# A change to a kernel

A Trainium2 kernel in Tile for eight cores. Each change is traced through the code before it is run; then its result is given, and at the end why.

## The inputs

From the reference program:

~~~python
kernel_name = 'mk_adaln_ffn_d2_seqx_r4_91ae7b'
~~~

The reference program's inputs, by name, type and shape, before any split over the cores:

~~~text
x: bfloat16 [32, 64, 1024]
cond_128: bfloat16 [32, 128]
fside_S_0: bfloat16 [64]
L0_cond_weight: bfloat16 [64, 16, 9]
L0_cond_c_weight: bfloat16 [64, 128]
L0_ffn_W: bfloat16 [1024, 1024]
L0_ffn_b: bfloat16 [1024]
L0_ffn_A: bfloat16 [64, 1024]
L0_ffn_B: bfloat16 [1024, 64]
L0_ffn_gate_w: bfloat16 [4, 1024]
L0_ffn_gate_b: bfloat16 [4]
L1_cond_W0: bfloat16 [128, 128]
L1_cond_b0: bfloat16 [128]
L1_cond_W1: bfloat16 [128, 128]
L1_cond_b1: bfloat16 [128]
L1_cond_W2: bfloat16 [128, 8]
L1_cond_b2: bfloat16 [8]
L1_cond_weight: bfloat16 [8, 64, 64, 1]
L1_cond_bias_k: bfloat16 [8, 64]
L1_ffn_W_base: bfloat16 [1024, 1024]
L1_ffn_b_base: bfloat16 [1024]
L1_ffn_W_router: bfloat16 [8, 1024]
L1_ffn_b_router: bfloat16 [8]
L1_ffn_lora_A: bfloat16 [8, 1024, 16]
L1_ffn_lora_B: bfloat16 [8, 16, 1024]
~~~

## The kernel

This version passes the check below.

~~~python
from concourse import bass, mybir
from concourse.libnrt import (
    PhysicalAddress,
    get_dma_mask_from_physical,
    logical_to_physical_core_id,
)
from concourse.masks import make_identity
BF = mybir.dt.bfloat16
F32 = mybir.dt.float32
ALU = mybir.AluOpType
AF = mybir.ActivationFunctionType
ET = mybir.EngineType
AX = mybir.AxisListType
RANKS = ("core_a", "core_b", "hbm")
GROUP = [list(range(8))]
PIECES = [(0, 0, 2), (0, 2, 4), (0, 4, 6), (0, 6, 8), (1, 0, 2), (1, 2, 4), (1, 4, 6), (1, 6, 8)]
STORES = [(0, 0), (0, 1), (1, 0), (0, 2), (1, 1), (2, 0), (1, 2), (2, 1), (3, 0), (2, 2), (4, 0), (3, 1), (3, 2), (5, 0),
          (4, 1), (4, 2), (6, 0), (5, 1), (7, 0), (6, 1), (7, 1)]
SPLIT = [[(1, 4), (4, 8)]] * 5 + [[(1, 8)]] * 3
FIRST = [sum(len(x) for x in SPLIT[:p]) for p in range(9)]
E0 = 512 + 72
E1 = 512 + 136
def input_shard_spec():
    return {
        "x": (RANKS, None, None),
        "cond_128": (RANKS, None),
        "L0_ffn_W": (RANKS, None),
        "L0_ffn_b": (RANKS,),
        "L0_ffn_A": (RANKS, None),
        "L0_ffn_gate_w": (("core_a", "core_b"), None),
        "L0_ffn_B": (RANKS, None),
        "L1_ffn_W_base": (RANKS, None),
        "L1_ffn_lora_A": (RANKS, None, None),
        "L1_ffn_W_router": (RANKS, None),
    }
def kernel(tc, ins, outs):
    nc = tc.nc
    pid = nc.sync.partition_id()
    with (
        tc.sbuf_pool(name="sb", bufs=1) as sb,
        tc.psum_pool(name="acc", bufs=4) as pacc,
        tc.psum_pool(name="cv", bufs=2) as pcv,
        tc.psum_pool(name="sm", bufs=2) as psm,
        tc.manual_schedule(engines={ET.PE, ET.SP, ET.Activation, ET.DVE, ET.Pool}),
    ):
        def T(shape, dt, name):
            return sb.tile(shape, dt, name=name)
        X = T([128, 2, 1032], BF, "X")
        edge = T([128, 8, 16], BF, "edge")
        elast = T([16, 16, 4], BF, "elast")
        XT = T([128, 2, 8, 8, 16], BF, "XT")
        XK = T([128, 2, 8, 130], BF, "XK")
        w0s = T([128, 1024], BF, "w0s")
        w1s = T([128, 1024], BF, "w1s")
        cw = T([64, 144], BF, "cw")
        cwt = T([128, 128], BF, "cwt")
        cwp = T([128, 24, 16], BF, "cwp")
        vecs = T([128, 128], BF, "vecs")
        bvec = T([128, 128], BF, "bvec")
        bk = T([128, 64], BF, "bk")
        fs = T([1, 64], BF, "fs")
        AG = T([128, 1024], BF, "AG")
        Bs = T([128, 128], BF, "Bs")
        gb = T([128, 4], BF, "gb")
        hh1 = T([128, 128], BF, "hh1")
        att = T([128, 8, 64], BF, "att")
        ums = [T([128, 128], BF, f"um{t}") for t in range(2)]
        br = T([128, 8], BF, "br")
        b2 = T([4, 8], BF, "b2")
        m0 = T([128, 128], BF, "m0")
        m1 = T([128, 128], BF, "m1")
        m2 = T([128, 8], BF, "m2")
        wk = T([128, 4, 64], BF, "wk")
        lAs = T([128, 8, 16], BF, "lAs")
        Wrs = T([128, 8], BF, "Wrs")
        lB = T([128, 1024], BF, "lB")
        wkc = T([128, 4, 64], BF, "wkc")
        bb = T([128, 1024], BF, "bb")
        mine0 = [T([128, 512], BF, "mine00"), T([128, E0], BF, "mine01")]
        mine1 = [T([128, E1], BF, "mine10"), T([128, 512], BF, "mine11")]
        mineB = T([128, 128], BF, "mineB")
        evB = T([128, 8, 128], BF, "evB")
        ev0 = [T([128, 8, 512], BF, "ev00"), T([128, 8, E0], BF, "ev01")]
        ev1 = [T([128, 8, E1], BF, "ev10"), T([128, 8, 512], BF, "ev11")]
        h0T = [T([128, 8, 128], BF, f"h0T{t}") for t in range(2)]
        h1T = [T([128, 8, 128], BF, f"h1T{t}") for t in range(2)]
        x1 = [T([128, 1024], BF, f"x1{t}") for t in range(2)]
        x1b = [T([128, 1024], F32, f"x1b{t}") for t in range(2)]
        own = [T([128, 128 * (r1 - r0)], BF, f"own{i}") for i, (t, r0, r1) in enumerate(PIECES)]
        gats = [[T([128, hi - lo, 128 * (r1 - r0)], BF, f"gat{i}{lo}") for lo, hi in SPLIT[i]] for i, (t, r0, r1) in enumerate(PIECES)]
        xv = ins["x"].rearrange("(t b) c l -> t (b c) l", b=2)
        warm = T([128, 512], BF, "warm")
        nc.vector.memset(warm[:], 0.0)
        for z in (cwp[:], edge[:], X[:, :, 0:4], AG[:], vecs[:], mineB[64:128, :], cwt[64:128, :], Bs[:, 64:128], bvec[:], gb[:], br[:], bk[:]):
            nc.vector.memset(z, 0.0)
        def row(name):
            return ins[name][:].unsqueeze(0)
        nc.sync.dma_start(out=w0s[:], in_=ins["L0_ffn_W"][:, :])
        nc.sync.dma_start(out=cw[:], in_=ins["L0_cond_weight"].rearrange("o i k -> o (i k)"))
        nc.sync.dma_start(out=X[:, 0, 4:1028], in_=xv[0, :, :])
        nc.sync.dma_start(out=X[:, 1, 4:1028], in_=xv[1, :, :])
        nc.sync.dma_start(out=elast[:], in_=ins["x"].rearrange("n (g c) l -> (n g) c l", g=4)[:, :, 1020:1024])
        nc.sync.dma_start(out=Bs[:, 0:64], in_=ins["L0_ffn_B"][:, :])
        nc.sync.dma_start(out=AG[0:8, :], in_=ins["L0_ffn_A"][:, :])
        nc.sync.dma_start(out=cwt[0:64, :], in_=ins["L0_cond_c_weight"][:, :])
        nc.sync.dma_start(out=bvec[0:1, :], in_=row("L1_cond_b0"))
        nc.sync.dma_start(out=bvec[1:2, :], in_=row("L1_cond_b1"))
        nc.sync.dma_start(out=m0[:], in_=ins["L1_cond_W0"][:, :])
        nc.sync.dma_start(out=w1s[:], in_=ins["L1_ffn_W_base"][:, :])
        nc.sync.dma_start(out=lAs[:], in_=ins["L1_ffn_lora_A"].rearrange("e (p j) r -> p (e j) r", j=8))
        nc.sync.dma_start(out=Wrs[:], in_=ins["L1_ffn_W_router"].rearrange("e (p j) -> p (e j)", j=8))
        nc.sync.dma_start(out=gb[0:1, :], in_=row("L0_ffn_gate_b"))
        nc.sync.dma_start(out=bk[::16, :], in_=ins["L1_cond_bias_k"][:, :])
        ident = T([128, 128], BF, "ident")
        make_identity(nc, ident[:])
        ones = T([128, 128], BF, "ones")
        nc.vector.memset(ones[:], 1.0)
        gsc = T([1, 8], F32, "gsc")
        nc.scalar.activation(gsc[:], ones[0:1, 0:8], AF.Gelu)
        onef = T([128, 8], F32, "onef")
        nc.vector.memset(onef[:], 1.0)
        BD = T([128, 2, 128], BF, "BD")
        uT = T([128, 2, 128], BF, "uT")
        ki = T([128, 8], F32, "ki")
        I2 = T([128, 64], BF, "I2")
        shared = [evB[:], *[e[:] for e in ev0], *[e[:] for e in ev1], *[g[:] for gg in gats for g in gg]]
        with tc.collective(replica_groups=GROUP, shared_outs=shared, sems=6 + FIRST[-1]) as cc:
            sems = cc.sems
            sent = sems[-1]
            def share(dst, src, sem):
                inc = cc.remote_dma_broadcast_einops(dst[:], src[:], remote_sem=sem, local_sem=sent, repeat="R p f -> S p R f")
                cc.wait_inc(sem, inc, acquire=[dst[:]])
            rot = [0]
            def sm(shape, dt):
                rot[0] += 1
                return psm.tile(shape, dt, name="sm") if rot[0] % 2 else pcv.tile(shape, dt, name="cv")
            def acc1(shape=(128, 512)):
                return pacc.tile(list(shape), F32, name="acc")
            wps = psm.tile([128, 512], F32, name="sm")
            nc.gpsimd.dma_start(out=vecs[0:4, :], in_=ins["cond_128"][:, :])
            nc.gpsimd.dma_start(out=AG[8:9, :], in_=ins["L0_ffn_gate_w"][:, :])
            nc.gpsimd.dma_start(out=fs[:], in_=row("fside_S_0"))
            nc.gpsimd.dma_start(out=mineB[64:65, :], in_=row("L0_ffn_b"))
            def keep_warm(n):
                for _ in range(n):
                    nc.tensor.matmul(wps[:], lhsT=warm[:, 0:128], rhs=warm[:], start=True, stop=True)
            def flip(dst, src, n):
                nc.tensor.matmul(dst, lhsT=src, rhs=ident[:, 0:n], start=True, stop=True)
            def wtrans(src, dst, i, strided, eng):
                pt = sm([128, 4, 128], BF)
                for j in range(4):
                    jj = 4 * i + j
                    nc.tensor.transpose(pt[:, j, :], src[:, jj::8] if strided else src[:, jj * 128:(jj + 1) * 128], ident[:])
                eng(out=dst[i][:, 0:512], in_=pt[:].rearrange("p j o -> p (j o)"))
            def by_position(t):
                for h, eng in ((0, nc.vector.tensor_copy), (1, nc.scalar.copy)):
                    pt = pacc.tile([128, 4, 128], BF, name="acc")
                    for k in range(4):
                        p = 4 * h + k
                        nc.tensor.transpose(pt[:, k, :], X[:, t, p:p + 1024:8], ident[:])
                    eng(out=XT[:, t, :, 4 * h:4 * h + 4, :].rearrange("i k p c -> i p k c"), in_=pt[:].rearrange("i p (k c) -> i p k c", c=16))
            def by_block(t):
                for h, eng in ((0, nc.vector.tensor_copy), (1, nc.scalar.copy)):
                    pt = sm([128, 4, 128], BF)
                    for g in range(4):
                        nc.tensor.transpose(pt[:, g, :], XT[:, t, 4 * h + g, :, :].rearrange("i p c -> i (p c)"), ident[:])
                    eng(out=XK[:, t, 4 * h:4 * h + 4, 0:128], in_=pt[:])
            def conv_mm(t, q):
                ps = acc1((128, 4, 128))
                for k in range(8):
                    b, g = divmod(k, 4)
                    for i in range(2):
                        nc.tensor.matmul(
                            ps[:, :, b * 64 + g * 16:b * 64 + g * 16 + 16],
                            lhsT=XK[:, t, k, i:i + 128],
                            rhs=TW[:, i, 4 * q:4 * q + 4, 16 * g:16 * g + 16], start=(i == 0), stop=(i == 1))
                return ps
            def conv_ev(t, q, ps):
                nc.vector.tensor_tensor(
                    out=h0T[t][:, 4 * q:4 * q + 4, :], in0=ps[:],
                    in1=ctx[:, t * 128:(t + 1) * 128].unsqueeze(1).to_broadcast([128, 4, 128]), op=ALU.add)
            def ffn0_route(t, between=None):
                ps = psm.tile([128, 8, 9], F32, name="sm")
                for j in range(8):
                    nc.tensor.matmul(ps[:], lhsT=h0T[t][:, j, :], rhs=ev0[1][:, :, 512 + 9 * j:521 + 9 * j], start=(j == 0), stop=(j == 7))
                    if j == 0:
                        nc.tensor.matmul(ps[:, 0::2, 8], lhsT=ones[:], rhs=gb[:], start=False, stop=False)
                if between:
                    between()
                sc = T([128, 4], F32, f"sc{t}")
                M = T([128, 3], F32, f"M{t}")
                um = ums[t]
                nc.scalar.copy(out=um[:, 0:8], in_=ps[:, 0, 0:8])
                nc.vector.tensor_tensor_scan(out=sc[:], data0=onef[:, 0:4], data1=ps[:, 0::2, 8], initial=-3e38,
                                             op0=ALU.mult, op1=ALU.max)
                nc.vector.tensor_scalar(out=M[:], in0=sc[:, 0:3], scalar1=sc[:, 3:4], scalar2=None, op0=ALU.is_lt)
                for k, (a, b) in enumerate(((8, 16), (16, 32), (32, 64))):
                    nc.scalar.mul(out=um[:, a:b].rearrange("p (r i) -> p r i", i=8), in_=ps[:, a // 8:b // 8, 0:8], mul=M[:, k:k + 1])
                return um
            def ffn0_main(t, lo, hi, acc, hs=(0, 1)):
                for h in hs:
                    for j in range(lo, hi):
                        nc.tensor.matmul(acc[h][:], lhsT=h0T[t][:, j, :],
                                         rhs=ev0[j // 4][:, 4 * h:4 * h + 4, (j % 4) * 128:(j % 4) * 128 + 128],
                                         start=(j == 0), stop=False)
            def ffn0_u(t, um):
                pt = psm.tile([128, 128], BF, name="sm")
                nc.tensor.transpose(pt[:], um[:], ident[:])
                nc.scalar.copy(out=uT[:, t, :], in_=pt[:])
            def ffn0_fin(t, acc, hs=(0, 1)):
                for h in hs:
                    nc.tensor.matmul(acc[h][:], lhsT=uT[0:65, t, :], rhs=evB[0:65, 4 * h:4 * h + 4, :], start=False, stop=True)
            def ffn0_out(t, acc, hs=(0, 1)):
                for h in hs:
                    sl = slice(512 * h, 512 * h + 512)
                    nc.vector.tensor_tensor(out=x1[t][:, sl], in0=acc[h][:], in1=X[:, t, 4 + 512 * h:516 + 512 * h], op=ALU.add)
            def x1_bias(t):
                for h in range(2):
                    sl = slice(512 * h, 512 * h + 512)
                    nc.gpsimd.tensor_tensor(out=x1b[t][:, sl], in0=x1[t][:, sl], in1=bb[:, sl], op=ALU.add)
            def cond1(t):
                for q in range(2):
                    ps = pcv.tile([128, 4, 128], F32, name="cv")
                    for jq in range(4):
                        j = 4 * q + jq
                        nc.tensor.matmul(ps[:, jq, :], lhsT=x1[t][:, j::8], rhs=BD[:, t, :], start=True, stop=True)
                    nc.vector.tensor_tensor(
                        out=h1T[t][:, 4 * q:4 * q + 4, :], in0=ps[:],
                        in1=agb[:, t * 128:(t + 1) * 128].unsqueeze(1).to_broadcast([128, 4, 128]), op=ALU.add)
            def ffn1_route(t):
                ps = psm.tile([128, 8, 17], F32, name="sm")
                for j in range(8):
                    nc.tensor.matmul(ps[:], lhsT=h1T[t][:, j, :], rhs=ev1[0][:, :, 512 + 17 * j:529 + 17 * j], start=(j == 0), stop=(j == 7))
                    if j == 0:
                        nc.tensor.matmul(ps[:, :, 16], lhsT=ones[:], rhs=br[:], start=False, stop=False)
                zs = T([128, 8], F32, f"zs{t}")
                cs = T([128, 8], F32, f"cs{t}")
                tk = T([128, 8], F32, f"tk{t}")
                tau = T([128, 1], F32, f"tau{t}")
                wt = T([128, 8], F32, f"wt{t}")
                hg = T([128, 128], BF, f"hg{t}")
                nc.vector.max(out=zs[:], in_=ps[:, :, 16])
                nc.vector.tensor_tensor_scan(out=cs[:], data0=onef[:], data1=zs[:], initial=-1.0, op0=ALU.mult, op1=ALU.add)
                nc.vector.tensor_tensor_reduce(out=tk[:], in0=cs[:], in1=ki[:], scale=1.0, scalar=-3e38,
                                               op0=ALU.mult, op1=ALU.max, accum_out=tau[:])
                nc.vector.tensor_scalar(out=wt[:], in0=ps[:, :, 16], scalar1=tau[:], scalar2=0.0, op0=ALU.subtract, op1=ALU.max)
                nc.vector.tensor_tensor(out=hg[:].rearrange("p (e r) -> p e r", e=8), in0=ps[:, :, 0:16],
                                        in1=wt[:].unsqueeze(2).to_broadcast([128, 8, 16]), op=ALU.mult)
                return hg
            def hg_t(t, hg):
                hgT = T([128, 128], BF, f"hgT{t}")
                pt = psm.tile([128, 128], BF, name="sm")
                nc.tensor.transpose(pt[:], hg[:], ident[:])
                nc.scalar.copy(out=hgT[:], in_=pt[:])
                return hgT
            def ffn1_mm(p, lo, hi, acc):
                t, r0, r1 = PIECES[p]
                for j in range(lo, hi):
                    nc.tensor.matmul(acc[:, 0:(r1 - r0) * 128], lhsT=h1T[t][:, j, :],
                                     rhs=ev1[j // 4][:, r0:r1, (j % 4) * 128:(j % 4) * 128 + 128],
                                     start=(j == 0), stop=False)
            def ffn1_fin(p, acc, hgT):
                t, r0, r1 = PIECES[p]
                sl = slice(128 * r0, 128 * r1)
                n = (r1 - r0) * 128
                nc.tensor.matmul(acc[:, 0:n], lhsT=hgT[:], rhs=lB[:, sl], start=False, stop=True)
                nc.vector.tensor_tensor(out=own[p][:], in0=acc[:, 0:n], in1=x1b[t][:, sl], op=ALU.add)
                gather(p)
            def gather(p):
                for arm in tc.SwitchCoreId([ET.Pool]):
                    me = arm.logical % 8
                    phys = [logical_to_physical_core_id(arm.logical - me + r, arm.node_id_4, trn_type="TRN2") for r in range(8)]
                    masks = [get_dma_mask_from_physical(c, phys[0]) for c in phys]
                    pa = PhysicalAddress.from_phys(phys[0])
                    for i, (lo, hi) in enumerate(SPLIT[p]):
                        sem = sems[5 + FIRST[p] + i]
                        if lo <= me < hi:
                            cc.remote_dma(gats[p][i][:, me - lo, :], own[p][:], remote_sem=sem, pid=pa.pnc, routing_id=pa.rid,
                                          dma_engine_mask=masks[me], local_sem=sent)
                            if p == len(PIECES) - 1:
                                cc.wait_inc(sent, 5 * nc.gpsimd.remote_dma_broadcast_local_sem_inc + len(PIECES) * masks[me].bit_count(),
                                            acquire_for_writing=[z[:] for z in (mineB, *mine0, *mine1, *own)], block_collective=True)
                    if me == 0 and p == len(PIECES) - 1:
                        for q in range(len(PIECES)):
                            for i, (lo, hi) in enumerate(SPLIT[q]):
                                cc.wait_inc(sems[5 + FIRST[q] + i], sum(m.bit_count() for m in masks[lo:hi]), acquire=[gats[q][i][:]], block_collective=True)
                        cc.wait_inc(sent, 5 * nc.gpsimd.remote_dma_broadcast_local_sem_inc, block_collective=True,
                                    acquire_for_writing=[z[:] for z in (mineB, *mine0, *mine1)])
            def load_last(h):
                sl = slice(512 * h, 512 * h + 512)
                nc.gpsimd.dma_start(out=bb[:, sl], in_=row("L1_ffn_b_base")[:, sl].to_broadcast([128, 512]))
                nc.gpsimd.dma_start(out=lB[:, sl], in_=ins["L1_ffn_lora_B"].rearrange("e r o -> (e r) o")[:, sl])
            keep_warm(5)
            TW = T([128, 2, 8, 64], BF, "TW")
            def bands(i):
                pt = sm([128, 8, 64], F32)
                for q in range(8):
                    flip(pt[:, q, :], cwp[:, 7 + 8 * i - q:15 + 8 * i - q, :].rearrange("o p c -> o (p c)"), 64)
                nc.scalar.copy(out=TW[:, i, :, :], in_=pt[:])
            nc.vector.tensor_copy(out=cwp[0:64, 7:16, :], in_=cw[:].rearrange("o (i k) -> o k i", k=9))
            wtrans(w0s, mine0, 0, True, nc.vector.tensor_copy)
            share(ev0[0], mine0[0], sems[0])
            bands(0)
            bands(1)
            nc.gpsimd.dma_start(out=m1[:], in_=ins["L1_cond_W1"][:, :])
            nc.gpsimd.dma_start(out=m2[:], in_=ins["L1_cond_W2"][:, :])
            nc.gpsimd.dma_start(out=b2[:], in_=row("L1_cond_b2").to_broadcast([4, 8]))
            for z in (hh1, att):
                nc.gpsimd.memset(z[:], 0.0)
            for um in ums:
                nc.gpsimd.memset(um[:, 64:128], 0.0)
                nc.gpsimd.memset(um[:, 64:65], 1.0)
            by_position(0)
            nc.vector.tensor_copy(out=edge[0:16, 0:4, :], in_=elast[:].rearrange("r c p -> r p c"))
            by_position(1)
            cwT = T([128, 64], BF, "cwT")
            cT = T([128, 4], BF, "cT")
            pt = sm([128, 512], F32)
            flip(pt[:, 128:256], Bs[:], 128)
            flip(pt[:, 16:80], cwt[:], 64)
            flip(pt[:, 80:84], vecs[:], 4)
            flip(pt[:, 0:16], edge[:].rearrange("r p c -> r (p c)"), 16)
            pa = acc1((128, 8, 9))
            for j in range(4):
                flip(pa[:, j, :], AG[:, j::8], 9)
            nc.vector.tensor_copy(out=cwT[:], in_=pt[:, 16:80])
            nc.vector.tensor_copy(out=cT[:], in_=pt[:, 80:84])
            nc.vector.tensor_copy(out=XK[:, :, :, 128], in_=pt[:, 0:16].rearrange("p (t k) -> p t k", t=2))
            nc.scalar.copy(out=mineB[0:64, :], in_=pt[0:64, 128:256])
            by_block(0)
            for j in range(4, 8):
                flip(pa[:, j, :], AG[:, j::8], 9)
            cp = T([128, 4, 64], BF, "cp")
            nc.vector.tensor_tensor(out=cp[:], in0=cwT[:].unsqueeze(1).to_broadcast([128, 4, 64]),
                                    in1=cT[:].unsqueeze(2).to_broadcast([128, 4, 64]), op=ALU.mult)
            nc.vector.tensor_tensor(out=cp[0:1, :, :], in0=cp[0:1, :, :], in1=fs[:].unsqueeze(1).to_broadcast([1, 4, 64]), op=ALU.add)
            by_block(1)
            pw = pacc.tile([128, 4, 128], BF, name="acc")
            for j in range(4):
                nc.tensor.transpose(pw[:, j, :], w0s[:, j + 4::8], ident[:])
            c00 = conv_mm(0, 0)
            ctx = T([128, 256], F32, "ctx")
            pc = sm([128, 4, 64], F32)
            nc.tensor.matmul(pc[:], lhsT=ones[:], rhs=cp[:], start=True, stop=True)
            nc.vector.tensor_copy(out=ctx[:], in_=pc[:].rearrange("p n o -> p (n o)"))
            nc.scalar.copy(out=mine0[1][:, 0:512], in_=pw[:].rearrange("p j o -> p (j o)"))
            nc.scalar.copy(out=mine0[1][:, 512:584], in_=pa[:].rearrange("p j r -> p (j r)"))
            share(ev0[1], mine0[1], sems[1])
            share(evB, mineB, sems[4])
            nc.gpsimd.dma_start(out=wk[:], in_=ins["L1_cond_weight"].rearrange("(j a) o i u -> (a o) j (i u)", a=2))
            nc.gpsimd.dma_start(out=br[0:1, :], in_=row("L1_ffn_b_router"))
            c01 = conv_mm(0, 1)
            conv_ev(0, 0, c00)
            conv_ev(0, 1, c01)
            c10 = conv_mm(1, 0)
            conv_ev(1, 0, c10)
            ml = mine1[0][:, 512:648].rearrange("p (j f) -> p j f", f=17)
            nc.gpsimd.tensor_copy(out=ml[:, :, 0:16], in_=lAs[:])
            nc.gpsimd.tensor_copy(out=ml[:, :, 16], in_=Wrs[:])
            c11 = conv_mm(1, 1)
            conv_ev(1, 1, c11)
            pt = sm([128, 2], F32)
            flip(pt[:], bvec[:], 2)
            bT = T([128, 2], F32, "bT")
            nc.scalar.copy(out=bT[:], in_=pt[:])
            ph = sm([128, 4], F32)
            nc.tensor.matmul(ph[:], lhsT=m0[:], rhs=cT[:], start=True, stop=True)
            hh0 = T([128, 4], BF, "hh0")
            nc.scalar.activation(hh0[:], ph[:], AF.Gelu, bias=bT[:, 0:1])
            a0 = [acc1(), acc1()]
            ffn0_main(0, 0, 1, a0, (0,))
            wtrans(w1s, mine1, 0, True, nc.scalar.copy)
            share(ev1[0], mine1[0], sems[2])
            ffn0_main(0, 0, 1, a0, (1,))
            wtrans(w1s, mine1, 1, True, nc.vector.tensor_copy)
            nc.vector.tensor_tensor(out=I2[:], in0=ident[:, 0:64], in1=ident[:, 64:128], op=ALU.add)
            ph = sm([128, 4], F32)
            nc.tensor.matmul(ph[:], lhsT=m1[:], rhs=hh0[:], start=True, stop=True)
            nc.scalar.activation(hh1[:, 0:4], ph[:], AF.Gelu, bias=bT[:, 1:2])
            load_last(0)
            nc.gpsimd.memset(BD[:], 0.0)
            for k in range(8):
                nc.gpsimd.memset(ki[:, k:k + 1], 1.0 / (k + 1))
            nc.gpsimd.tensor_copy(out=wkc[:], in_=wk[:])
            share(ev1[1], mine1[1], sems[3])
            load_last(1)
            ffn0_main(0, 1, 3, a0)
            pl = sm([128, 8], F32)
            nc.tensor.matmul(pl[:], lhsT=hh1[:], rhs=m2[:], start=True, stop=True)
            lg = T([4, 8], F32, "lg")
            nc.vector.tensor_tensor(out=lg[:], in0=pl[0:4, :], in1=b2[:], op=ALU.add)
            nmx = T([4, 1], F32, "nmx")
            nc.vector.tensor_reduce(out=nmx[:], in_=lg[:], axis=AX.X, op=ALU.max, negate=True)
            ex = T([4, 8], F32, "ex")
            sm_ = T([4, 1], F32, "sm_")
            nc.scalar.activation(ex[:], lg[:], AF.Exp, bias=nmx[:], accum_out=sm_[:])
            rc = T([4, 1], F32, "rc")
            nc.vector.reciprocal(out=rc[:], in_=sm_[:])
            nc.vector.tensor_scalar(out=att[0:4, :, :], in0=ex[:].unsqueeze(2).to_broadcast([4, 8, 64]), scalar1=rc[:], scalar2=None, op0=ALU.mult)
            ffn0_main(0, 3, 4, a0)
            a1 = [acc1(), acc1()]
            ffn0_main(1, 0, 2, a1)
            attP = T([128, 16], BF, "attP")
            attT = T([128, 4], BF, "attT")
            def att_transposed():
                pa = sm([128, 20], F32)
                for j in range(4):
                    nc.tensor.matmul(pa[:, 4 * j:4 * j + 4], lhsT=att[:, 2 * j:2 * j + 2, :].rearrange("n a o -> n (a o)"),
                                     rhs=ident[:, 0:4], start=True, stop=True)
                nc.tensor.matmul(pa[:, 16:20], lhsT=att[:].rearrange("n k o -> n (k o)")[:, ::4], rhs=ident[:, 0:4], start=True, stop=True)
                nc.scalar.copy(out=attP[:], in_=pa[:, 0:16])
                nc.scalar.copy(out=attT[:], in_=pa[:, 16:20])
            um0 = ffn0_route(0, att_transposed)
            D = T([128, 4, 4, 64], BF, "D")
            nc.vector.tensor_tensor(out=D[:], in0=wkc[:].unsqueeze(2).to_broadcast([128, 4, 4, 64]),
                                    in1=attP[:].rearrange("p (j n) -> p j n", n=4).unsqueeze(3).to_broadcast([128, 4, 4, 64]), op=ALU.mult)
            bp = T([128, 4, 64], BF, "bp")
            nc.vector.tensor_tensor(out=bp[:], in0=bk[:].unsqueeze(1).to_broadcast([128, 4, 64]),
                                    in1=attT[:].unsqueeze(2).to_broadcast([128, 4, 64]), op=ALU.mult)
            ffn0_main(0, 4, 7, a0)
            ffn0_u(0, um0)
            ffn0_main(0, 7, 8, a0)
            ffn0_fin(0, a0, (0,))
            ffn0_out(0, a0, (0,))
            pg = sm([128, 2, 64], F32)
            for t in range(2):
                for j in range(4):
                    nc.tensor.matmul(pg[:, t, :], lhsT=D[:, j, 2 * t:2 * t + 2, :].rearrange("p b i -> p (b i)"),
                                     rhs=I2[:], start=(j == 0), stop=(j == 3))
            nc.scalar.copy(out=BD[0:64, :, 0:64], in_=pg[0:64, :, :])
            nc.scalar.copy(out=BD[64:128, :, 64:128], in_=pg[64:128, :, :])
            ffn0_fin(0, a0, (1,))
            ffn0_out(0, a0, (1,))
            pb = sm([128, 256], F32)
            nc.tensor.matmul(pb[:], lhsT=ones[:], rhs=bp[:], start=True, stop=True)
            agb = T([128, 256], F32, "agb")
            nc.scalar.copy(out=agb[:], in_=pb[:])
            um1 = ffn0_route(1)
            ffn0_main(1, 2, 3, a1)
            cond1(0)
            x1_bias(0)
            ffn0_main(1, 3, 5, a1)
            hg0 = ffn1_route(0)
            ffn0_main(1, 5, 7, a1)
            ffn0_u(1, um1)
            b0 = acc1()
            ffn1_mm(0, 0, 4, b0)
            hgT0 = hg_t(0, hg0)
            ffn0_main(1, 7, 8, a1, (0,))
            ffn0_fin(1, a1, (0,))
            ffn0_out(1, a1, (0,))
            ffn1_mm(0, 4, 8, b0)
            ffn1_fin(0, b0, hgT0)
            ffn0_main(1, 7, 8, a1, (1,))
            ffn0_fin(1, a1, (1,))
            ffn0_out(1, a1, (1,))
            x1_bias(1)
            b1 = acc1()
            ffn1_mm(1, 0, 8, b1)
            ffn1_fin(1, b1, hgT0)
            cond1(1)
            b2_ = acc1()
            ffn1_mm(2, 0, 8, b2_)
            ffn1_fin(2, b2_, hgT0)
            hg1 = ffn1_route(1)
            b2_ = acc1()
            ffn1_mm(3, 0, 8, b2_)
            ffn1_fin(3, b2_, hgT0)
            b3 = acc1()
            ffn1_mm(4, 0, 4, b3)
            hgT1 = hg_t(1, hg1)
            ffn1_mm(4, 4, 8, b3)
            ffn1_fin(4, b3, hgT1)
            for p in (5, 6, 7):
                b = acc1()
                ffn1_mm(p, 0, 8, b)
                ffn1_fin(p, b, hgT1)
            cc.settled(sems[5:])
            ov = outs[0].rearrange("(R t b) c l -> t (b c) R l", R=8, t=2)
            with tc.If(pid == 0):
                for p, k in STORES:
                    t, r0, r1 = PIECES[p]
                    lo, hi = (0, 1) if k == 0 else SPLIT[p][k - 1]
                    src = own[p][:].unsqueeze(1) if k == 0 else gats[p][k - 1][:]
                    nc.sync.dma_start(out=ov[t, :, lo:hi, 128 * r0:128 * r1], in_=src)
~~~

## The check

Each version is built for the chip and then run in the instruction-level simulator with its race detector on. The run must end, and the outputs must be finite and agree with the reference within bounds. A version can fail by a data race, a semaphore race, a deadlock, NaN or inf, wrong values, a read of memory that it has not written, or a refusal by the build. The simulator fills memory that was never written with NaN and refuses most reads of bytes that still belong to an earlier tile. Tile gives a tile its slot at its first write; tiles of one tag take their slots in the order in which the code first writes them, while other ready work may be reordered; a deadlock over slots is found when the kernel is built. The race detector takes semaphore waits and drains, with what follows from them, as order. Queue order serves between TensorE's matmuls and transposes, except in the row-tile case below; on another engine it does not order a compute instruction's write after an earlier compute instruction's read, whatever the distance. It also counts as data races, when nothing orders them, two engines on one PSUM bank and 32-partition quadrant, reads included; two matmuls from different row tiles of one tiling mode into one bank and quadrant; and two Pool instructions in which different Q7 cores both read or both write the same 16 partitions, the cores being counted from each operand's start partition. A wait on an engine's compute instruction covers its earlier compute instructions. Most reads of SBUF or PSUM bytes last written under another tensor's name are refused, padding included.

## Change 1, to the kernel above

~~~diff
--- before.py
+++ after.py
@@ -59,7 +59,8 @@
         bvec = T([128, 128], BF, "bvec")
         bk = T([128, 64], BF, "bk")
         fs = T([1, 64], BF, "fs")
-        AG = T([128, 1024], BF, "AG")
+        AG = T([9, 1024], BF, "AG")
+        AGd = T([128, 8, 128], BF, "AGd")
         Bs = T([128, 128], BF, "Bs")
         gb = T([128, 4], BF, "gb")
         hh1 = T([128, 128], BF, "hh1")
@@ -91,17 +92,21 @@
         xv = ins["x"].rearrange("(t b) c l -> t (b c) l", b=2)
         warm = T([128, 512], BF, "warm")
         nc.vector.memset(warm[:], 0.0)
-        for z in (cwp[:], edge[:], X[:, :, 0:4], AG[:], vecs[:], mineB[64:128, :], cwt[64:128, :], Bs[:, 64:128], bvec[:], gb[:], br[:], bk[:]):
+        for z in (cwp[:], edge[:], X[:, :, 0:4], vecs[:], mineB[64:128, :], cwt[64:128, :], Bs[:, 64:128], bvec[:], gb[:], br[:], bk[:], AGd[:], hh1[:], att[:]):
             nc.vector.memset(z, 0.0)
+        for um in ums:
+            nc.vector.memset(um[:, 64:128], 0.0)
+            nc.vector.memset(um[:, 64:65], 1.0)
         def row(name):
             return ins[name][:].unsqueeze(0)
-        nc.sync.dma_start(out=w0s[:], in_=ins["L0_ffn_W"][:, :])
-        nc.sync.dma_start(out=cw[:], in_=ins["L0_cond_weight"].rearrange("o i k -> o (i k)"))
+        nc.scalar.dma_start(out=cw[:], in_=ins["L0_cond_weight"].rearrange("o i k -> o (i k)"))
+        for r in (slice(0, 64), slice(64, 128)):
+            nc.sync.dma_start(out=w0s[r, :], in_=ins["L0_ffn_W"][r, :])
         nc.sync.dma_start(out=X[:, 0, 4:1028], in_=xv[0, :, :])
         nc.sync.dma_start(out=X[:, 1, 4:1028], in_=xv[1, :, :])
+        nc.sync.dma_start(out=AG[0:8, :], in_=ins["L0_ffn_A"][:, :])
         nc.sync.dma_start(out=elast[:], in_=ins["x"].rearrange("n (g c) l -> (n g) c l", g=4)[:, :, 1020:1024])
         nc.sync.dma_start(out=Bs[:, 0:64], in_=ins["L0_ffn_B"][:, :])
-        nc.sync.dma_start(out=AG[0:8, :], in_=ins["L0_ffn_A"][:, :])
         nc.sync.dma_start(out=cwt[0:64, :], in_=ins["L0_cond_c_weight"][:, :])
         nc.sync.dma_start(out=bvec[0:1, :], in_=row("L1_cond_b0"))
         nc.sync.dma_start(out=bvec[1:2, :], in_=row("L1_cond_b1"))
@@ -298,18 +303,20 @@
                     flip(pt[:, q, :], cwp[:, 7 + 8 * i - q:15 + 8 * i - q, :].rearrange("o p c -> o (p c)"), 64)
                 nc.scalar.copy(out=TW[:, i, :, :], in_=pt[:])
             nc.vector.tensor_copy(out=cwp[0:64, 7:16, :], in_=cw[:].rearrange("o (i k) -> o k i", k=9))
-            wtrans(w0s, mine0, 0, True, nc.vector.tensor_copy)
+            pt0 = psm.tile([128, 4, 128], BF, name="sm")
+            def w0_rows(r):
+                for j in range(4):
+                    nc.tensor.transpose(pt0[:, j, r], w0s[r, j::8], ident[r, r])
+            w0_rows(slice(0, 64))
+            bands(0)
+            w0_rows(slice(64, 128))
+            nc.vector.tensor_copy(out=mine0[0][:], in_=pt0[:].rearrange("p j o -> p (j o)"))
             share(ev0[0], mine0[0], sems[0])
-            bands(0)
             bands(1)
+            nc.gpsimd.tensor_copy(out=AGd[0:9, :, :], in_=AG[:].rearrange("r (p j) -> r j p", j=8))
             nc.gpsimd.dma_start(out=m1[:], in_=ins["L1_cond_W1"][:, :])
             nc.gpsimd.dma_start(out=m2[:], in_=ins["L1_cond_W2"][:, :])
             nc.gpsimd.dma_start(out=b2[:], in_=row("L1_cond_b2").to_broadcast([4, 8]))
-            for z in (hh1, att):
-                nc.gpsimd.memset(z[:], 0.0)
-            for um in ums:
-                nc.gpsimd.memset(um[:, 64:128], 0.0)
-                nc.gpsimd.memset(um[:, 64:65], 1.0)
             by_position(0)
             nc.vector.tensor_copy(out=edge[0:16, 0:4, :], in_=elast[:].rearrange("r c p -> r p c"))
             by_position(1)
@@ -320,16 +327,11 @@
             flip(pt[:, 16:80], cwt[:], 64)
             flip(pt[:, 80:84], vecs[:], 4)
             flip(pt[:, 0:16], edge[:].rearrange("r p c -> r (p c)"), 16)
-            pa = acc1((128, 8, 9))
-            for j in range(4):
-                flip(pa[:, j, :], AG[:, j::8], 9)
             nc.vector.tensor_copy(out=cwT[:], in_=pt[:, 16:80])
             nc.vector.tensor_copy(out=cT[:], in_=pt[:, 80:84])
             nc.vector.tensor_copy(out=XK[:, :, :, 128], in_=pt[:, 0:16].rearrange("p (t k) -> p t k", t=2))
             nc.scalar.copy(out=mineB[0:64, :], in_=pt[0:64, 128:256])
             by_block(0)
-            for j in range(4, 8):
-                flip(pa[:, j, :], AG[:, j::8], 9)
             cp = T([128, 4, 64], BF, "cp")
             nc.vector.tensor_tensor(out=cp[:], in0=cwT[:].unsqueeze(1).to_broadcast([128, 4, 64]),
                                     in1=cT[:].unsqueeze(2).to_broadcast([128, 4, 64]), op=ALU.mult)
@@ -338,6 +340,9 @@
             pw = pacc.tile([128, 4, 128], BF, name="acc")
             for j in range(4):
                 nc.tensor.transpose(pw[:, j, :], w0s[:, j + 4::8], ident[:])
+            pa = acc1((128, 8, 9))
+            for j in range(8):
+                flip(pa[:, j, :], AGd[:, j, :], 9)
             c00 = conv_mm(0, 0)
             ctx = T([128, 256], F32, "ctx")
             pc = sm([128, 4, 64], F32)
~~~

### Trace

1. The hunks, in order.
- `AG` shrinks to `[9, 1024]`. A new `AGd` `[128, 8, 128]` bf16 adds 2048 bytes per partition.
- The Vector memset list drops `AG[:]` and gains `AGd[:]`, `hh1[:]`, `att[:]`. The `ums` memsets move from Pool to Vector.
- `cw` loads from the Activation queue. `w0s` loads as rows 0:64 and 64:128. `AG[0:8]` loads earlier.
- `wtrans(w0s, mine0, 0, ...)` becomes `pt0` (tag `sm`), filled by two `w0_rows` calls with `bands(0)` between them. A Pool copy fills `AGd[0:9]`.
- The eight `AG` flips become `AGd` flips into `pa` (tag `acc`), now after `pw`.

2. Space. The large items per partition are `gats` 28672, `ev1` 18560, `ev0` 17536, `x1b` 8192, and `h0T`, `h1T`, `x1`, `own`, `XT`, `XK`, `X` at about 4 KiB each. With the small tiles the sum is near 140 KB against about 208 KiB usable, so another 2048 bytes fits.

3. Who writes `AGd` before PE reads all 128 partitions? Vector memsets it whole, then `nc.gpsimd.tensor_copy(out=AGd[0:9, :, :], ...)` overwrites nine partitions. It reads `AG[0:9]`, and rows 0:8 and row 8 both come from DMAs under the name `AG`. Tile tracks these overlaps and supplies the waits. Both operands are SBUF starting at partition 0, legal for Pool.

4. Index values. `"r (p j) -> r j p"` with j=8 puts `AG[r, 8p+j]` at `AGd[r, j, p]`. The old flip took `AG[:, j::8]`, whose column p is 8p+j. For j=0, p=1 both give column 8; for j=7, p=127 both give 1023. Rows 9 to 127 are zero, so `ident[:, 0:9]` yields the same `[128, 9]` block.

5. Moved memsets. `hh1[:, 0:4]` is later written by Scalar, `att[0:4]` by Vector, `um[:, 0:64]` by Scalar. The one-column memset at 64:65 still follows the wider zero memset in code. Each zero write precedes its consumers, and Tile orders the overlapping writes. No removed Pool line carried a collective wait.

6. Tag `acc`, 4 slots. `by_position(0)` and `by_position(1)` take four. Then come `pw`, `pa`, `c00`, `c01`; each position tile was read by its copy earlier in the code. `c10` needs the slot of `pw`, read by `nc.scalar.copy(out=mine0[1][:, 0:512], ...)` earlier, and `c11` needs that of `pa`, read on the next line. No cycle.

7. Tags `sm` and `cv`. `pt0` bypasses `sm()`, so `rot` is one lower from here on. `wps` holds one `sm` slot until `keep_warm(5)` ends, and `pt0` takes the other. `bands(0)` has `rot`=1 and takes `sm`, the slot freed by `wps`; `bands(1)` takes `cv`. The mixed `pt` (`rot`=3) takes `sm` after the Vector copy of `pt0`. `by_block` uses 4 to 7, `pc` 8, `bvec` 9, `ph` 10, the two `wtrans` 11 and 12, `ph` 13, `pl` 14.

8. A middle case: `att_transposed` now gets `rot`=15, tag `sm`, while the route tile `ps` is live. That is two `sm` tiles in two slots, and earlier holders 11 and 13 have been read. `ffn0_u` then needs one of these two slots; the last reads of `att_transposed`'s tile are its `nc.scalar.copy` lines and those of `ps` the `nc.scalar.mul` lines, all before it. `pg` is 16 on `cv`, `pb` is 17 on `sm`, and `cond1` takes the slots of `pl` and `pg`. Every release precedes its need in code, so there is no deadlock.

9. Values in `pt0`. For r = 0:64, `transpose(pt0[:, j, r], w0s[r, j::8], ident[r, r])` has a `[64, 128]` input and a `[128, 64]` output. For r = 64:128 it fills the other 64 columns, and `ident[64:128, 64:128]` is an identity on the same partitions. Offsets are 256j and 256j+128 bytes, runs are 64 bf16, so each pair fills an aligned word. Nothing accumulates, so cleared written-bits do no harm. The numbers equal those of the old `wtrans`.

10. Which part of the array does each transpose use? The first four read SBUF partitions 0 to 63 (K=64, start 0); the last four read 64 to 127 (K=64, start 64). The Trainium skill's TensorE page ties the row tile to the operands' start partition. These are therefore row tiles 0 and 64 of one 64-row mode. Both write PSUM partitions 0 to 127 of the single 2 KiB bank of `pt0`, so all four quadrants are shared.

11. Is there a wait between the two groups? The Trainium skill's PSUM page says that row tiles of one mode writing one bank and quadrant collide and that software must synchronise them. Tile gives two TensorE instructions queue order only. The second group waits for the second `w0s` DMA, which depends on no transpose of the first group. The Vector read of `pt0` comes only after both groups. No semaphore or drain orders group one before group two.

12. Does `bands(0)` order them? It puts eight `flip` matmuls with K=128 between the groups. Those are another tiling mode, so queue order might hold from group one to them and from them to group two, and the pair would be ordered through them. The check takes waits and drains "with what follows from them", and excepts row tiles from queue order. Whether full-array matmuls carry the order across is not settled by a printed line. Their own waits (for `cwp` and the slot of `wps`) name nothing in group one. Judged as a pair, the accesses are unordered.

13. The other new accesses. `cw` on the Activation queue is a plain HWDGE load, consumed by the Vector copy into `cwp` under Tile's wait. The split `w0s` loads write disjoint rows; the `pw` transposes over all of `w0s` need both. `share(ev0[0], mine0[0], sems[0])` still follows the complete write of `mine0[0]`, and the sequence of shares is unchanged.

14. Weighing. Space, slots, values, initialisation and the collective all close. What remains is `pt0`: two row tiles of one mode writing one bank and all its quadrants, separated only by queue order and eight full-array matmuls. If that intermediate order counts, the version passes; otherwise a data race on `pt0` is met first. The forecast is the data race, with real doubt from step 12.

Verdict before the run: it fails with a data race (chance of passing: 42 in 100).

### Result

The version failed with a data race.

~~~text
concourse.bass_interp.WorkerRaceCondition: Worker process crashed during simulation: 1 (exit code 1), 2 (exit code 1), 3 (exit code 1), 4 (exit code 1), 5 (exit code 1), 6 (exit code 1), 7 (exit code 1), 8 (exit code 1)
Worker 1 raised bass_rust.PsumBankConflict: PSUM bank conflict (core 0): PE WRITE(sm_249) and the earlier PE WRITE(sm_249) both use PSUM bank 7, partitions 0-31, and nothing orders them: the earlier instruction is PE instruction #18 and engine PE is only synchronized with PE instructions through #10. PSUM collision: two Tensor Engine matmuls from different row tiles (stationary operands at SBUF partitions 0 and 64, tiling mode 64x128) write the same PSUM bank quadrant (partitions 0-127 and 0-127) without ordering. The PE array runs different row tiles of one tiling mode concurrently; on trn2 t [cut]
Prior Instruction I-253 :  PE Matmult out=[dt.bfloat16@sm_249_set+384:[[512, 128], [1, 64]]] in=[dt.bfloat16@ident_219_set:[[128, 64], [1, 64]], dt.bfloat16@w0s_115_set+3:[[1024, 64], [8, 128]]] start_tensor_calc=True stop_tensor_calc=True is_transpose=True tile_size=(64, 128) tile_position=(0, 0) ldweights=False  layer=timed_kernel
Current Instruction I-264 :  PE Matmult out=[dt.bfloat16@sm_249_set+64:[[512, 128], [1, 64]]] in=[dt.bfloat16@ident_219_set+8256:[[128, 64], [1, 64]], dt.bfloat16@w0s_115_set+65536:[[1024, 64], [8, 128]]] start_tensor_calc=True stop_tensor_calc=True is_transpose=True tile_size=(64, 128) tile_position=(64, 0) ldweights=False  layer=timed_kernel
Prior Instruction Traceback:
File "kernel.py", line 310, in kernel
w0_rows(slice(0, 64))
File "kernel.py", line 309, in w0_rows
nc.tensor.transpose(pt0[:, j, r], w0s[r, j::8], ident[r, r])
~~~

## Trying a fix

Steps 10 and 11 found it: `I-253` (first `w0_rows`, partition 0) and `I-264` (second, partition 64) are 64x128 row tiles writing `sm_249`, bank 7. PE is synchronized only through #10, short of #18, so step 12's `bands(0)` carries no order. Each half needs its own bank.

~~~diff
--- before.py
+++ after.py
@@ -304,12 +304,12 @@
                 nc.scalar.copy(out=TW[:, i, :, :], in_=pt[:])
             nc.vector.tensor_copy(out=cwp[0:64, 7:16, :], in_=cw[:].rearrange("o (i k) -> o k i", k=9))
-            pt0 = psm.tile([128, 4, 128], BF, name="sm")
             def w0_rows(r):
+                pt = pacc.tile([128, 4, 64], BF, name="acc")
                 for j in range(4):
-                    nc.tensor.transpose(pt0[:, j, r], w0s[r, j::8], ident[r, r])
+                    nc.tensor.transpose(pt[:, j, :], w0s[r, j::8], ident[r, r])
+                nc.vector.tensor_copy(out=mine0[0][:].rearrange("p (j o) -> p j o", j=4)[:, :, r], in_=pt[:])
             w0_rows(slice(0, 64))
             bands(0)
             w0_rows(slice(64, 128))
-            nc.vector.tensor_copy(out=mine0[0][:], in_=pt0[:].rearrange("p j o -> p (j o)"))
             share(ev0[0], mine0[0], sems[0])
             bands(1)
~~~

Two live `acc` tiles hold two banks, so the row tiles no longer share one. The copies fill disjoint columns of `mine0[0]` before `share`. `by_position(1)` reuses both slots after those copies, and `pw`, `pa`, `c00`, `c01` still fit in four. Without `pt0`, the tag `sm` has one tile fewer. The `AGd` path and the moved memsets, not reached before the failure, could hide a second fault; they look sound. Chance of passing: 86 in 100.

The patched version passed the check.

The run confirms that two `acc` tiles, each with its own copy, pass; nothing was run on a chip. The patch cures the fault and adds no wait between the groups. "Each half needs its own bank" is too strong: a wait between the groups would also order them. Given up are the single copy into `mine0[0]` and two free `acc` slots: `by_position(1)` now waits for those copies. The `AGd` path passed only as part of the whole. One phrase of the try is wrong: in the order of the code the moved memsets stand on Vector before the copy into `cwp` that `bands(0)` reads, so they had run before the failure; the Pool copy into `AGd` and the later readers had not been reached.

## Why change 1 failed

Different row tiles of one tiling mode may not write one bank and quadrant unordered; the check states the rule, and so does the PSUM page of the Trainium skill. Before the change `wtrans` transposed all 128 partitions at once, so there was one row tile and queue order served. Harm on a chip is unclear: the page reports a measured error for two such writes, but here full-array matmuls lie between the groups.

The trace in hindsight. The forecast was right. Steps 9 to 11 found the pair and step 11 decided it: "No semaphore or drain orders group one before group two". The result settles the doubt in step 12 for the checker: eight full-array matmuls in between do not order the two row tiles.

To carry over. When two transposes or matmuls use different row tiles of one tiling mode, check that they write different PSUM banks or different quadrants, or have a semaphore wait or a drain between them; full-array matmuls issued in between did not count as order here.
